# A change to a kernel

A Trainium2 kernel in Tile. Each change is traced through the code before it is run; then its result is given, and at the end why.

## The inputs

The reference program's inputs, by name, type and shape:

~~~text
x: float32 [32, 128, 128]
ctx_1024: float32 [32, 128, 128]
L0_xattn_Wq: float32 [128, 128]
L0_xattn_bq: float32 [128]
L0_xattn_Wk: float32 [128, 128]
L0_xattn_bk: float32 [128]
L0_xattn_Wv: float32 [128, 128]
L0_xattn_bv: float32 [128]
L0_xattn_Wo: float32 [128, 128]
L0_xattn_bo: float32 [128]
L0_ffn_conf_w: float32 [8, 128]
L0_ffn_conf_b: float32 [8]
L0_ffn_gate_w: float32 [8, 512, 128]
L0_ffn_up_w: float32 [8, 512, 128]
L0_ffn_down_w: float32 [8, 128, 512]
L0_ffn_wealth: float32 [8]
~~~

## The kernel

This version passes the check below.

~~~python
from contextlib import ExitStack
import concourse.bass as bass
import concourse.tile as tile
from concourse import mybir
from concourse._compat import with_exitstack
from concourse.bass import ds
from concourse.masks import make_identity
F32 = mybir.dt.float32
FR = mybir.dt.float32r
BF = mybir.dt.bfloat16
I32 = mybir.dt.int32
AF = mybir.ActivationFunctionType
ALU = mybir.AluOpType
AX = mybir.AxisListType
PSUM = bass.MemoryType.PSUM
DRAM = bass.MemoryType.DRAM
NB, P, D = 32, 128, 128
H, DH = 16, 8
E, FF = 8, 512
NC = FF // P
E, FF = 8, 512
NC = FF // P
GS = [8, 8, 8, 8]
TT = 256
CAP = NB * P + TT
PADROW = E * CAP
RW = D + E + 1
EPS = 1e-5
GU = 2 * FF
WW = GU + NC * D
NTILES = (2 * NB * P + E * (TT - 1)) // TT
class Background:
    def __init__(self):
        self.q = []
    def add(self, gen):
        self.q.append(gen)
    def step(self, n=1):
        while n and self.q:
            try:
                next(self.q[0])
                n -= 1
            except StopIteration:
                self.q.pop(0)
    def drain(self):
        while self.q:
            self.step()
@with_exitstack
def build(ctx, tc, x_d, ctxT_d, wqkv_d, wo_d, woT_d, brow_d, bo_d, borow_d, confw_d,
          confb_d, wealth_d, w_d, out):
    nc = tc.nc
    V, S, GP, PE, SP = nc.vector, nc.scalar, nc.gpsimd, nc.tensor, nc.sync
    ET = mybir.EngineType
    ctx.enter_context(tc.manual_schedule(engines={ET.PE, ET.DVE, ET.Activation, ET.SP}))
    cp = ctx.enter_context(tc.tile_pool(name="c", bufs=1))
    dp = ctx.enter_context(tc.tile_pool(name="d", bufs=1, space=DRAM))
    pp = ctx.enter_context(tc.tile_pool(name="p", bufs=8, space=PSUM))
    wp = ctx.enter_context(tc.tile_pool(name="w", bufs=2))
    def bank():
        return pp.tile([P, 512], F32, tag="ps", name="ps", bufs=8)
    def C(shape, dt, name):
        return cp.tile(shape, dt, name=name, tag=name)
    def T(shape, name, bufs=2, dt=F32, tag=None):
        return wp.tile(shape, dt, name=name, tag=tag or name, bufs=bufs)
    S.preload_act_table_set("natural_log_exp_and_others")
    XS = dp.tile([PADROW + TT, RW], F32, name="XS")
    bg = Background()
    xg, cg = {}, {}
    def load_x(b0, b1):
        t = C([P, b1 - b0, D], F32, f"x{b0}")
        SP.dma_start(t, x_d[b0:b1].rearrange("b p h -> p b h"))
        for b in range(b0, b1):
            xg[b] = t[:, b - b0, :]
    def load_c(b0, b1):
        t = T([P, 4 * P], "cT", 3)
        SP.dma_start(t[:, :(b1 - b0) * P], ctxT_d[:, b0 * P:b1 * P])
        for b in range(b0, b1):
            cg[b] = t[:, (b - b0) * P:(b - b0 + 1) * P]
    def load(name, shape, src):
        t = C(shape, F32, name)
        SP.dma_start(t, src)
        return t
    load_x(0, 2)
    wqkv = load("wqkv", [P, 3 * D], wqkv_d)
    confw = load("confw", [E, D], confw_d)
    braw = load("braw", [P, 3 * D], brow_d)
    load_c(0, 2)
    woT = load("woT", [P, D], woT_d)
    wo = C([P, D + E], F32, "wo")
    SP.dma_start(wo[:, :D], wo_d)
    boraw = C([P, D + E], F32, "boraw")
    SP.dma_start(boraw[:, :D], borow_d)
    bo = load("bo", [P, 1], bo_d)
    load_x(2, 8)
    load_c(2, 4)
    confb = load("confb", [P, E], confb_d)
    wealth = load("wealth", [P, E], wealth_d)
    ident = C([P, P], F32, "ident")
    make_identity(nc, ident)
    ones = C([P, P], BF, "ones")
    GP.memset(ones, 1.0)
    b3 = C([P, 3 * D], BF, "b3")
    GP.memset(b3, 0.0)
    brow = C([P, 3 * D + E], BF, "brow")
    GP.memset(brow, 0.0)
    GP.memset(brow[96:97, 0:256], 1.0)
    neg1 = C([P, 1], F32, "neg1")
    GP.memset(neg1, -1.0)
    bo3 = C([P, D + E], BF, "bo3")
    GP.memset(bo3, 0.0)
    tri = C([P, P], F32, "tri")
    GP.memset(tri, 1.0)
    GP.affine_select(out=tri, in_=tri, compare_op=ALU.is_ge, fill=0.0, base=0,
                     pattern=[[1, P]], channel_multiplier=-1)
    it_i = C([P, 64], I32, "it_i")
    GP.iota(it_i, pattern=[[1, 64]], base=0, channel_multiplier=0)
    ids = C([P, NB], I32, "ids")
    GP.iota(ids, pattern=[[P, NB]], base=0, channel_multiplier=1)
    def rsqrt(y, a, v):
        V.tensor_scalar(y.bitcast(I32), v.bitcast(I32), -0.5, 1597463007.0, ALU.mult, ALU.add)
        yield
        for _ in range(3):
            V.tensor_tensor(a, y, y, ALU.mult)
            yield
            V.scalar_tensor_tensor(a, a, -0.5, v, ALU.mult, ALU.mult)
            yield
            V.scalar_tensor_tensor(y, a, 1.5, y, ALU.add, ALU.mult)
            yield
    ln1 = {}
    def norm1(b0, b1, here):
        n = b1 - b0
        nm, m2, r, a = (C([P, n], F32, f"{k}{b0}") for k in ("l1nm", "l1m2", "l1r", "l1a"))
        if here:
            for i in range(n):
                bst = T([P, 6], "bst", 2)
                mv = T([P, 2], "mv", 2)
                V.bn_stats(bst, xg[b0 + i])
                V.bn_aggr(mv, bst)
                V.tensor_scalar(nm[:, i:i + 1], mv[:, 0:1], -1.0, None, ALU.mult)
                V.tensor_scalar(m2[:, i:i + 1], mv[:, 1:2], EPS, None, ALU.add)
        else:
            for i in range(n):
                S.activation(T([P, D], "junk", 2), xg[b0 + i], AF.Identity, accum_out=nm[:, i:i + 1])
                yield
            V.tensor_scalar(nm, nm, -1.0 / D, None, ALU.mult)
            yield
            for i in range(n):
                S.activation(T([P, D], "junk", 2), xg[b0 + i], AF.Square, bias=nm[:, i:i + 1],
                             accum_out=m2[:, i:i + 1])
                yield
            V.tensor_scalar(m2, m2, 1.0 / D, EPS, ALU.mult, ALU.add)
            yield
        yield from rsqrt(r, a, m2)
        V.tensor_tensor(nm, nm, r, ALU.mult)
        yield
        V.tensor_tensor(m2, m2, r, ALU.mult)
        yield
        for i in range(n):
            ln1[b0 + i] = (r[:, i:i + 1], nm[:, i:i + 1], m2[:, i:i + 1])
    for _ in norm1(0, 2, True):
        pass
    def split3(f, raw, n):
        a0 = T([P, 3 * D], "ex", 2, BF)
        a1 = T([P, 3 * D], "kv", 2, BF)
        r1 = T([P, 3 * D], "m")
        V.tensor_copy(a0[:, :n], raw)
        V.tensor_tensor(r1[:, :n], raw, a0[:, :n], ALU.subtract)
        V.tensor_copy(a1[:, :n], r1[:, :n])
        V.tensor_copy(f[0:1, :], a0[0:1, :n])
        V.tensor_copy(f[32:33, :], a1[32:33, :n])
        V.tensor_tensor(f[64:65, :], r1[64:65, :n], a1[64:65, :n], ALU.subtract)
    split3(b3, braw, 3 * D)
    V.tensor_copy(brow[0:96, 0:256], b3[0:96, 0:256])
    V.tensor_copy(brow[0:96, 264:392], b3[0:96, 256:384])
    cmean = C([E, 1], F32, "cmean")
    V.tensor_reduce(cmean, confw, AX.X, ALU.add)
    cwc = C([E, D], F32, "cwc")
    V.tensor_scalar(cmean, cmean, 1.0 / D, None, ALU.mult)
    V.tensor_scalar(cwc, confw, cmean, None, ALU.subtract)
    ps = bank()
    PE.transpose(ps[:, :E], cwc, ident[:E, :E])
    wq = C([P, D + E], F32, "wq")
    V.tensor_copy(wq[:, D:], ps[:, :E])
    V.tensor_copy(wq[:, :D], wqkv[:, 0:D])
    def late_setup():
        ps = bank()
        PE.matmul(ps[:, :E], lhsT=woT, rhs=wq[:, D:], start=True, stop=True)
        V.tensor_copy(wo[:, D:], ps[:, :E])
        borep = T([P, P], "ex")
        V.tensor_copy(borep, bo.to_broadcast([P, P]))
        ps = bank()
        PE.matmul(ps[:, :E], lhsT=borep, rhs=wq[:, D:], start=True, stop=True)
        V.tensor_copy(boraw[:, D:], ps[:, :E])
        split3(bo3, boraw, D + E)
    stri = C([P, P], BF, "stri")
    it = C([P, 64], F32, "it")
    code = C([P, E], F32, "code")
    ebase = C([P, E], F32, "ebase")
    thr = C([P, E, 16], F32, "thr")
    thr0 = C([P, E, 16], F32, "thr0")
    pad = C([P, 2, RW], F32, "pad")
    pid = C([P, 2], I32, "pid")
    zr = C([P, 2, D], F32, "zr")
    base = [C([P, E], BF, "base0")]
    done = C([P, E], F32, "done")
    def later_setup():
        GP.memset(pad, 0.0)
        GP.iota(pid, pattern=[[P, 2]], base=NB * P, channel_multiplier=1)
        GP.memset(zr, 0.0)
        GP.memset(base[0], 0.0)
        GP.memset(done, 0.0)
        SP.dma_start(out[NB * P:NB * P + TT, :].rearrange("(a p) h -> p a h", p=P), zr)
        V.tensor_tensor(stri, tri, ident, ALU.subtract)
        yield
        V.tensor_copy(it, it_i)
        yield
        V.tensor_scalar(code, it[:, :E], -1.0, float(E), ALU.mult, ALU.add)
        yield
        V.tensor_scalar(ebase, it[:, :E], float(CAP), None, ALU.mult)
        yield
        V.tensor_scalar(thr, it[:, 0:16].unsqueeze(1).to_broadcast([P, E, 16]), float(TT), float(TT),
                        ALU.mult, ALU.add)
        yield
        V.tensor_scalar(thr0, thr, float(TT), None, ALU.subtract)
        yield
        V.tensor_copy(pad[:, :, RW - 1:RW].bitcast(I32), pid.unsqueeze(2))
        pad_rows(XS[PADROW:PADROW + TT, :])
        yield
    st = {}
    grp = {}
    for g, n in enumerate(GS):
        for i in range(n):
            grp[sum(GS[:g]) + i] = (g, i)
    x1g, lgg, ssg, m2g, rtg, posg, cnt = {}, {}, {}, {}, {}, {}, {}
    def xn_act(b):
        while b not in ln1:
            bg.step()
        r, nmr, _ = ln1[b]
        xn = T([P, D], "xn")
        S.activation(xn, xg[b], AF.Identity, bias=nmr, scale=r)
        st[b] = dict(xn=xn)
    def xn_T(b):
        ps = bank()
        PE.transpose(ps[:, :P], st[b]["xn"], ident)
        xnT = T([P, P], "xnT")
        S.copy(xnT, ps[:, :P])
        st[b]["xnT"] = xnT
    def qkv(b):
        d = st[b]
        pa = bank()
        c = cg[b]
        PE.matmul(pa[:, 0:392], lhsT=ones, rhs=brow, start=True, stop=False)
        PE.matmul(pa[:, 0:128], lhsT=c, rhs=wqkv[:, D:2 * D], start=False, stop=False)
        PE.matmul(pa[:, 264:392], lhsT=c, rhs=wqkv[:, 2 * D:3 * D], start=False, stop=False)
        PE.matmul(pa[:, 128:264], lhsT=d["xnT"], rhs=wq, start=False, stop=True)
        ex = T([P, 256], "ex")
        S.activation(ex, pa[:, 0:256], AF.Exp, bias=neg1)
        vc = T([P, E + D], "vc", 6)
        S.copy(vc, pa[:, 256:392])
        kq = T([P, 256], "kq", 3)
        V.scalar_tensor_tensor(kq, ex, 1.0, pa[:, 0:256], ALU.min, ALU.max)
        kv = T([P, DH, H, DH], "kv")
        GP.tensor_tensor(
            kv, vc[:, E:].rearrange("p (h k) -> p h k", h=H).unsqueeze(1).to_broadcast([P, DH, H, DH]),
            kq[:, 0:128].rearrange("p (h d) -> p d h", h=H).unsqueeze(3).to_broadcast([P, DH, H, DH]),
            ALU.mult)
        d.update(vc=vc, kq=kq, kv=kv)
    def zsum(b):
        d = st[b]
        pz = bank()
        PE.matmul(pz[:, :P], lhsT=d["kq"][:, 128:256], rhs=tri, start=True, stop=True)
        y0 = T([P, P], "y0", 4)
        S.activation(y0, pz[:, :P], AF.Ln)
        S.activation(y0, y0, AF.Exp, scale=-1.0)
        d.update(pz=pz, y0=y0)
    def zfix(b):
        d = st[b]
        a = T([P, P], "za")
        V.scalar_tensor_tensor(a, d["pz"][:, :P], -1.0, d["y0"], ALU.mult, ALU.mult)
        d.update(za=a)
    def sums(b, i):
        d = st[b]
        kv = d["kv"].rearrange("p d h k -> p (d h k)")
        if i == 0:
            d["m"] = T([P, DH, H, DH], "m")
        m = d["m"]
        ps = bank()
        PE.matmul(ps, lhsT=tri, rhs=kv[:, 512 * i:512 * i + 512], start=True, stop=True)
        q = d["kq"][:, 128:256].rearrange("p (h d) -> p d h", d=DH)[:, 4 * i:4 * i + 4, :]
        V.tensor_tensor(m[:, 4 * i:4 * i + 4], ps.rearrange("p (d h k) -> p d h k", h=H, k=DH),
                        q.unsqueeze(3).to_broadcast([P, 4, H, DH]), ALU.mult)
    def half(b):
        m = st[b]["m"]
        V.tensor_tensor(m[:, 0:4], m[:, 0:4], m[:, 4:8], ALU.add)
    def resT(b):
        d = st[b]
        m = d["m"].rearrange("p d h k -> p d (h k)")
        ps = bank()
        for i in range(4):
            PE.matmul(ps[:, :P], lhsT=m[:, i, :], rhs=ident, start=(i == 0), stop=(i == 3))
        d["pr"] = ps
    def oT(b):
        d = st[b]
        t, o = T([P, P], "rt0"), T([P, P], "oT")
        V.tensor_tensor(t, d["pr"][:, :P], d["y0"], ALU.mult)
        V.scalar_tensor_tensor(o, d["za"], 2.0, t, ALU.add, ALU.mult)
        d["oT"] = o
    def proj(b):
        d = st[b]
        pw = bank()
        PE.matmul(pw[:, :D + E], lhsT=ones, rhs=bo3, start=True, stop=False)
        PE.matmul(pw[:, :D + E], lhsT=d["oT"], rhs=wo, start=False, stop=True)
        d["pw"] = pw
    def resid(b):
        d = st.pop(b)
        pw = d["pw"]
        g, i = grp[b]
        if i == 0:
            x1g[g] = T([P, GS[g], D], "x1")
            lgg[g] = T([P, GS[g], E], "lg")
            ssg[g] = T([P, GS[g]], "ss")
            m2g[g] = T([P, GS[g]], "m2")
        V.scalar_tensor_tensor(x1g[g][:, i, :], pw[:, :D], 1.0, xg[b], ALU.mult, ALU.add,
                               accum_out=ssg[g][:, i:i + 1])
        V.tensor_scalar(ssg[g][:, i:i + 1], ssg[g][:, i:i + 1], -1.0 / D, None, ALU.mult)
        V.scalar_tensor_tensor(lgg[g][:, i, :], d["vc"][:, :E], ln1[b][2], pw[:, D:D + E], ALU.mult, ALU.add)
        S.activation(T([P, D], "junk", 2), x1g[g][:, i, :], AF.Square, bias=ssg[g][:, i:i + 1],
                     accum_out=m2g[g][:, i:i + 1])
    def bc(ap, n):
        return ap.unsqueeze(2).to_broadcast([P, n, E])
    def eb(ap, n):
        return ap.unsqueeze(1).to_broadcast([P, n, E])
    def route(g):
        G = GS[g]
        b0 = sum(GS[:g])
        x1, lg, nm, m2 = x1g.pop(g), lgg.pop(g), ssg.pop(g), m2g.pop(g)
        q = SP.dma_start(out[b0 * P:(b0 + G) * P, :].rearrange("(b p) h -> p b h", p=P), x1)
        tc.declare_no_dep(q.ins, group="add", reason="other tokens")
        r, a = T([P, G], "l2r"), T([P, G], "l2a")
        V.tensor_scalar(m2, m2, 1.0 / D, EPS, ALU.mult, ALU.add)
        yield
        yield from rsqrt(r, a, m2)
        V.tensor_tensor(nm, nm, r, ALU.mult)
        yield
        rt = T([P, G, RW], "rt")
        GP.tensor_copy(rt[:, :, RW - 1:RW].bitcast(I32), ids[:, b0:b0 + G].unsqueeze(2))
        def t3(name, dt=F32):
            return T([P, G, E], name, 2, dt, "r_" + name)
        def t2(name, dt=F32):
            return T([P, G], name, 2, dt, "r_" + name)
        bid = t3("bid")
        V.tensor_tensor(bid, lg, bc(r, G), ALU.mult)
        yield
        V.tensor_tensor(bid, bid, eb(confb, G), ALU.add)
        yield
        S.activation(bid, bid, AF.Exp, scale=-1.0)
        yield
        hs = list(range(G))
        def h1():
            if hs:
                i = hs.pop(0)
                S.activation(rt[:, i, 0:D], x1[:, i, :], AF.Identity, bias=nm[:, i:i + 1], scale=r[:, i:i + 1])
        h1()
        V.tensor_scalar(bid, bid, 1.0, None, ALU.add)
        yield
        V.reciprocal(bid, bid)
        yield
        V.tensor_tensor(bid, bid, eb(wealth, G), ALU.mult)
        yield
        sel, top = [], []
        for k in range(2):
            m = t2(f"m{k}")
            V.tensor_reduce(m, bid, AX.X, ALU.max)
            yield
            h1()
            c = t3("cd")
            V.tensor_tensor(c, bid, bc(m, G), ALU.is_equal)
            yield
            h1()
            V.tensor_tensor(c, c, eb(code, G), ALU.mult)
            yield
            mx = t2("mx")
            V.tensor_reduce(mx, c, AX.X, ALU.max)
            yield
            h1()
            s = t3(f"s{k}")
            V.tensor_tensor(s, c, bc(mx, G), ALU.is_equal)
            yield
            sel.append(s)
            top.append(m)
            if k == 0:
                V.scalar_tensor_tensor(bid, s, -1e30, bid, ALU.mult, ALU.add)
                yield
            h1()
        w1, w2 = t2("w1"), t2("w2")
        V.tensor_tensor(w2, top[1], top[0], ALU.subtract)
        yield
        S.activation(w2, w2, AF.Exp)
        yield
        while hs:
            h1()
            yield
        sb = t3("sb", BF)
        V.tensor_tensor(sb, sel[0], sel[1], ALU.add)
        yield
        cum = T([P, G + 1, E], "cum", 2, BF)
        V.tensor_copy(cum[:, 0, :], base[g])
        yield
        for i in range(G):
            V.tensor_tensor(cum[:, i + 1, :], cum[:, i, :], sb[:, i, :], ALU.add)
            yield
        base.append(cum[:, G, :])
        ps = bank()
        PE.matmul(ps[:, 0:G * E], lhsT=stri, rhs=sb.rearrange("p g e -> p (g e)"), start=True, stop=False)
        PE.matmul(ps[:, 0:G * E], lhsT=ones, rhs=cum[:, 0:G, :].rearrange("p g e -> p (g e)"),
                  start=False, stop=True)
        PE.matmul(ps[:, G * E:G * E + E], lhsT=ones, rhs=cum[:, G, :], start=True, stop=True)
        V.tensor_scalar(w1, w2, 1.0, None, ALU.add)
        yield
        V.reciprocal(w1, w1)
        yield
        pos = t3("pos")
        V.tensor_tensor(pos, ps[:, 0:G * E].rearrange("p (g e) -> p g e", e=E), eb(ebase, G), ALU.add)
        yield
        n = T([P, E], "cnt", 2)
        V.tensor_copy(n, ps[:, G * E:G * E + E])
        yield
        V.tensor_tensor(w2, w2, w1, ALU.mult)
        yield
        u1, u2, p1, p2 = t3("u1"), t3("u2"), t3("p1"), t3("p2")
        V.tensor_tensor(p1, pos, sel[0], ALU.mult)
        yield
        V.tensor_tensor(p2, pos, sel[1], ALU.mult)
        yield
        V.tensor_tensor(u1, sel[0], bc(w1, G), ALU.mult)
        yield
        V.tensor_tensor(u2, sel[1], bc(w2, G), ALU.mult)
        yield
        pf = T([P, 2, G], "pf")
        posi = T([P, 2, G], "posi", 2, I32)
        V.tensor_reduce(pf[:, 0, :], p1, AX.X, ALU.add)
        yield
        V.tensor_reduce(pf[:, 1, :], p2, AX.X, ALU.add)
        yield
        V.tensor_tensor(rt[:, :, D:D + E], u1, u2, ALU.add)
        yield
        V.tensor_copy(posi, pf)
        yield
        cnt[g], rtg[g], posg[g] = n, rt, posi
    def scatter(b):
        g, i = grp[b]
        for k in range(2):
            q = GP.indirect_dma_start(
                out=XS[:, :], out_offset=bass.IndirectOffsetOnAxis(ap=posg[g][:, k, i:i + 1], axis=0),
                in_=rtg[g][:, i, :], in_offset=None)
            tc.declare_no_dep(q.ins, group="xs", reason="every row is written once")
            tc.declare_no_dep(q.ins, group="ld", reason="rows of later tiles")
            tc.add_to_no_dep_group("xs", q.ins)
    def pad_rows(dst):
        q = SP.dma_start(dst.rearrange("(a p) r -> p a r", p=P), pad)
        tc.declare_no_dep(q.ins, group="xs", reason="rows behind an expert's last")
        tc.declare_no_dep(q.ins, group="ld", reason="rows behind an expert's last")
        tc.add_to_no_dep_group("xs", q.ins)
    plan = {}
    def assign(g, N, last):
        n = cnt[g]
        def t1(name, w=E, dt=F32):
            return T([P, w], name, 1, dt, "a_" + name)
        if last:
            rp = t1("rp")
            V.tensor_tensor(rp, n, ebase, ALU.add)
            yield
            rpi = t1("rpi", E, I32)
            V.tensor_copy(rpi, rp)
            yield
            for e in range(E):
                rv = SP.value_load(rpi[0:1, e:e + 1], min_val=0, max_val=PADROW)
                pad_rows(XS[ds(rv, TT), :])
        cmp_ = T([P, E, 16], "cmp", 1)
        V.tensor_tensor(cmp_, n.unsqueeze(2).to_broadcast([P, E, 16]), thr0 if last else thr,
                        ALU.is_gt if last else ALU.is_ge)
        yield
        av = t1("av")
        V.tensor_reduce(av, cmp_, AX.X, ALU.add)
        yield
        V.tensor_tensor(av, av, done, ALU.subtract)
        yield
        cum = av
        for sh in (1, 2, 4):
            c2 = t1(f"cum{sh}")
            V.tensor_tensor(c2[:, sh:], cum[:, sh:], cum[:, :E - sh], ALU.add)
            V.tensor_copy(c2[:, :sh], cum[:, :sh])
            yield
            cum = c2
        oh = T([P, N, E], f"oh{g}", 1)
        le = T([P, N, E], f"le{g}", 1)
        V.tensor_tensor(le, eb(cum, N), bc(it[:, :N], N), ALU.is_le)
        yield
        bse = t1("bse")
        V.tensor_tensor(bse, done, av, ALU.add)
        yield
        V.tensor_scalar(oh[:, :, 0:1], le[:, :, 0:1], -1.0, 1.0, ALU.mult, ALU.add)
        V.tensor_tensor(oh[:, :, 1:], le[:, :, :E - 1], le[:, :, 1:], ALU.subtract)
        yield
        V.tensor_tensor(bse, bse, cum, ALU.subtract)
        yield
        e_f = t1("ef", N)
        V.tensor_reduce(e_f, le, AX.X, ALU.add)
        yield
        V.scalar_tensor_tensor(bse, bse, float(TT), ebase, ALU.mult, ALU.add)
        yield
        V.tensor_tensor(le, oh, eb(bse, N), ALU.mult)
        yield
        row = t1("row", N)
        V.tensor_reduce(row, le, AX.X, ALU.add)
        yield
        V.scalar_tensor_tensor(row, it[:, :N], float(TT), row, ALU.mult, ALU.add)
        yield
        reg = T([P, 2, N], f"reg{g}", 1, I32)
        if last:
            inv = t1("inv", N)
            V.tensor_scalar(inv, e_f, float(E), float(PADROW), ALU.is_equal, ALU.mult)
            yield
            V.tensor_tensor(row, row, inv, ALU.add)
            yield
            V.tensor_scalar(row, row, float(PADROW), None, ALU.min)
            V.tensor_scalar(e_f, e_f, float(E - 1), None, ALU.min)
            yield
        else:
            al = t1("al")
            V.tensor_reduce(al, oh.rearrange("p t e -> p e t"), AX.X, ALU.add)
            yield
            V.tensor_tensor(done, done, al, ALU.add)
            yield
        V.tensor_scalar(reg[:, 1, :], e_f, float(WW), None, ALU.mult)
        V.tensor_copy(reg[:, 0, :], row)
        yield
        plan[g] = (reg, oh)
    tiles = {}
    def t_load(t, reg, oh, i):
        rv = SP.value_load(reg[0:1, 0, i:i + 1], min_val=0, max_val=PADROW)
        ev = SP.value_load(reg[0:1, 1, i:i + 1], min_val=0, max_val=(E - 1) * WW)
        wt = T([P, WW], "wt", 3)
        SP.dma_start(wt, w_d[:, ds(ev, WW)])
        xs = T([P, 2, RW], "xs", 4)
        q = SP.dma_start(xs, XS[ds(rv, TT), :].rearrange("(a p) r -> p a r", p=P))
        tc.add_to_no_dep_group("ld", q.ins)
        tiles[t] = dict(wt=wt, xs=xs, oh=oh[:, i, :])
    def t_in(t):
        z = tiles[t]
        xs, wt = z["xs"], z["wt"]
        ps = bank()
        for a in range(2):
            PE.transpose(ps[:, a * P:(a + 1) * P], xs[:, a, 0:D], ident)
        xh, xl = T([P, TT], "xh", 2, FR), T([P, TT], "xl", 2, FR)
        S.copy(xh, ps[:, :TT])
        V.tensor_tensor(xl, ps[:, :TT], xh.bitcast(F32), ALU.subtract)
        z.update(xh=xh, xl=xl, wh=T([P, GU], "wh", 2, FR), wl=T([P, GU], "wl", 2, FR),
                 hT=T([P, NC, TT], "hT"))
    def t_split(t, i):
        z = tiles[t]
        o = slice(512 * i, 512 * i + 512)
        S.copy(z["wh"][:, o], z["wt"][:, o])
        V.tensor_tensor(z["wl"][:, o], z["wt"][:, o], z["wh"][:, o].bitcast(F32), ALU.subtract)
    def t_weight(t):
        z = tiles[t]
        wm, w = T([P, 2, E], "wm"), T([P, 2], "wsel", 3)
        V.tensor_tensor(wm, z["xs"][:, :, D:D + E], z["oh"].unsqueeze(1).to_broadcast([P, 2, E]), ALU.mult)
        V.tensor_reduce(w, wm, AX.X, ALU.add)
        z["w"] = w
    def t_gu(t, c):
        z = tiles[t]
        ps = bank()
        for j in range(2):
            o = ps[:, j * TT:(j + 1) * TT]
            s = slice(256 * c + P * j, 256 * c + P * j + P)
            PE.matmul(o, lhsT=z["wh"][:, s], rhs=z["xh"], start=True, stop=False)
            PE.matmul(o, lhsT=z["wh"][:, s], rhs=z["xl"], start=False, stop=False)
            PE.matmul(o, lhsT=z["wl"][:, s], rhs=z["xh"], start=False, stop=True)
        sg = T([P, TT], "sg", 3)
        S.activation(sg, ps[:, 0:TT], AF.Silu)
        V.tensor_tensor(z["hT"][:, c, :], sg, ps[:, TT:2 * TT], ALU.mult)
    def t_down(t, c):
        z = tiles[t]
        if c == 0:
            z["py"] = bank()
        for a in range(2):
            PE.matmul(z["py"][:, a * P:(a + 1) * P], lhsT=z["hT"][:, c, a * P:(a + 1) * P],
                      rhs=z["wt"][:, GU + c * D:GU + (c + 1) * D],
                      start=(c == 0 and a == 0), stop=(c == NC - 1), skip_group_check=True)
    def t_out(t):
        z = tiles.pop(t)
        y = T([P, 2, D], "y", 3)
        for a in range(2):
            S.activation(y[:, a, :], z["py"][:, a * P:(a + 1) * P], AF.Copy, scale=z["w"][:, a:a + 1])
        for a in range(2):
            q = GP.indirect_dma_start(
                out=out, out_offset=bass.IndirectOffsetOnAxis(ap=z["xs"][:, a, RW - 1:RW].bitcast(I32), axis=0),
                in_=y[:, a, :], in_offset=None, compute_op=ALU.add)
            tc.declare_no_dep(q.ins, group=f"add{t}", reason="other tokens")
            tc.add_to_no_dep_group(f"add{t}", q.ins)
            tc.add_to_no_dep_group("add", q.ins)
    load_c(4, 8)
    load_x(8, 16)
    L1 = [(2, 8), (8, 16), (16, 24), (24, 32)]
    ready = []
    xn_act(0)
    xn_T(0)
    NS1 = sum(GS[:-1]) - 7
    for m in range(NB + 4):
        def live(k):
            return 0 <= m - k < NB
        if m == 0:
            for _ in norm1(2, 8, True):
                pass
            bg.add(later_setup())
        if m + 1 < NB:
            xn_act(m + 1)
        if live(4):
            resid(m - 4)
            g, i = grp[m - 4]
            if i == GS[g] - 1:
                bg.add(route(g))
                def then(g=g):
                    ready.extend(b for b in grp if grp[b][0] == g)
                    if g == len(GS) - 2:
                        yield from assign(g, NS1, False)
                    yield
                bg.add(then())
        bg.step(1)
        if live(3):
            oT(m - 3)
        bg.step(1)
        if live(0):
            qkv(m)
        bg.step(2)
        if m == 0:
            late_setup()
        if live(1):
            sums(m - 1, 0)
            bg.step(2)
            sums(m - 1, 1)
            bg.step(1)
            half(m - 1)
        bg.step(2)
        if live(2):
            resT(m - 2)
        if live(1):
            zsum(m - 1)
        bg.step(1)
        if m + 1 < NB:
            xn_T(m + 1)
        if live(3):
            proj(m - 3)
        bg.step(1)
        if live(1):
            zfix(m - 1)
        bg.step(1)
        if m in (1, 4, 17):
            b0 = {1: 8, 4: 16, 17: 24}[m]
            bg.add(norm1(b0, b0 + 8, False))
            if b0 + 16 <= NB:
                load_x(b0 + 8, b0 + 16)
        if m % 4 == 1 and m + 7 + 4 <= NB:
            load_c(m + 7, m + 11)
        if ready:
            scatter(ready.pop(0))
    g1, g2 = len(GS) - 2, len(GS) - 1
    def tail():
        while ready:
            scatter(ready.pop(0))
            yield
        yield from assign(g2, NTILES - NS1, True)
    bg.add(tail())
    while g1 not in plan:
        bg.step()
    def ld(t):
        if t >= NTILES:
            return
        g, i = (g1, t) if t < NS1 else (g2, t - NS1)
        while g not in plan:
            bg.step()
        t_load(t, *plan[g], i)
    ld(0)
    ld(1)
    t_in(0)
    t_split(0, 0)
    t_split(0, 1)
    t_weight(0)
    for t in range(NTILES):
        ld(t + 2)
        n = t + 1 < NTILES
        t_gu(t, 0)
        bg.step(4)
        if t > 0:
            t_down(t - 1, 3)
            t_out(t - 1)
        if n:
            t_split(t + 1, 0) if t + 1 in tiles and "wh" in tiles[t + 1] else None
        t_gu(t, 1)
        bg.step(4)
        t_down(t, 0)
        if n:
            t_in(t + 1)
            t_split(t + 1, 0)
        t_gu(t, 2)
        bg.step(4)
        t_down(t, 1)
        if n:
            t_split(t + 1, 1)
            t_weight(t + 1)
        t_gu(t, 3)
        bg.step(4)
        t_down(t, 2)
    t_down(NTILES - 1, 3)
    t_out(NTILES - 1)
def layout(a):
    import numpy as np
    A = np.ascontiguousarray
    f = "L0_ffn_"
    t = "L0_xattn_"
    rep = lambda v: A(np.broadcast_to(v, (P, v.shape[-1])))
    return dict(
        x=a["x"],
        ctxT=A(a["ctx_1024"].reshape(NB * P, D).T),
        wqkv=A(np.concatenate([a[t + "Wq"], a[t + "Wk"], a[t + "Wv"]], 1)),
        wo=a[t + "Wo"],
        woT=A(a[t + "Wo"].T),
        brow=rep(np.concatenate([a[t + "bk"], a[t + "bq"], a[t + "bv"]])),
        bo=A(a[t + "bo"].reshape(D, 1)),
        borow=rep(a[t + "bo"]),
        confw=a[f + "conf_w"],
        confb=rep(a[f + "conf_b"]),
        wealth=rep(a[f + "wealth"]),
        w=A(np.concatenate([
            np.stack([a[f + "gate_w"].reshape(E, NC, P, D), a[f + "up_w"].reshape(E, NC, P, D)], 2)
            .transpose(4, 0, 1, 2, 3).reshape(D, E, GU),
            a[f + "down_w"].transpose(0, 2, 1).reshape(E, NC, P, D).transpose(2, 0, 1, 3).reshape(P, E, NC * D),
        ], 2).reshape(P, E * WW)),
    )
def kernel(**inputs):
    import numpy as np
    import concourse.bacc as bacc
    from concourse.bass_utils import run_bass_kernel_spmd
    arrays = layout({k: np.asarray(v) for k, v in inputs.items()})
    nc = bacc.Bacc("TRN2", target_bir_lowering=False, num_devices=1)
    ins, args = {}, []
    for n, v in arrays.items():
        ins[f"in_{n}_dram"] = np.ascontiguousarray(v)
        args.append(nc.dram_tensor(f"in_{n}_dram", v.shape, mybir.dt.from_np(v.dtype), kind="ExternalInput").ap())
    out = nc.dram_tensor("out_0_dram", (NB * P + TT, D), F32, kind="ExternalOutput").ap()
    with tile.TileContext(nc) as tc:
        build(tc, *args, out)
    r = run_bass_kernel_spmd(nc, [ins], core_ids=[0])
    return r.results[0]["out_0_dram"][:NB * P].reshape(NB, P, D)
~~~

## The check

Each version is built for the chip and then run in the instruction-level simulator with its race detector on. The run must end, and the outputs must be finite and agree with the reference within bounds. A version can fail by a data race, a semaphore race, a deadlock, NaN or inf, wrong values, a read of memory that it has not written, or a refusal by the build. The simulator fills memory that was never written with NaN and refuses most reads of bytes that still belong to an earlier tile. Tile gives a tile its slot at its first write; tiles of one tag take their slots in the order in which the code first writes them, while other ready work may be reordered; a deadlock over slots is found when the kernel is built.

## Change 1, to the kernel above

~~~diff
--- before.py
+++ after.py
@@ -50,7 +50,7 @@
     nc = tc.nc
     V, S, GP, PE, SP = nc.vector, nc.scalar, nc.gpsimd, nc.tensor, nc.sync
     ET = mybir.EngineType
-    ctx.enter_context(tc.manual_schedule(engines={ET.PE, ET.DVE, ET.Activation, ET.SP}))
+    ctx.enter_context(tc.manual_schedule(engines={ET.PE, ET.DVE, ET.Activation, ET.Pool, ET.SP}))
     cp = ctx.enter_context(tc.tile_pool(name="c", bufs=1))
     dp = ctx.enter_context(tc.tile_pool(name="d", bufs=1, space=DRAM))
     pp = ctx.enter_context(tc.tile_pool(name="p", bufs=8, space=PSUM))
@@ -259,10 +259,12 @@
         kq = T([P, 256], "kq", 3)
         V.scalar_tensor_tensor(kq, ex, 1.0, pa[:, 0:256], ALU.min, ALU.max)
         kv = T([P, DH, H, DH], "kv")
-        GP.tensor_tensor(
-            kv, vc[:, E:].rearrange("p (h k) -> p h k", h=H).unsqueeze(1).to_broadcast([P, DH, H, DH]),
-            kq[:, 0:128].rearrange("p (h d) -> p d h", h=H).unsqueeze(3).to_broadcast([P, DH, H, DH]),
-            ALU.mult)
+        vb = vc[:, E:].rearrange("p (h k) -> p h k", h=H).unsqueeze(1).to_broadcast([P, 4, H, DH])
+        kb = kq[:, 0:128].rearrange("p (h d) -> p d h", h=H)
+        for i in range(2):
+            GP.tensor_tensor(kv[:, 4 * i:4 * i + 4], vb,
+                             kb[:, 4 * i:4 * i + 4].unsqueeze(3).to_broadcast([P, 4, H, DH]), ALU.mult)
+            scatter_next()
         d.update(vc=vc, kq=kq, kv=kv)
     def zsum(b):
         d = st[b]
@@ -341,7 +343,7 @@
         yield from rsqrt(r, a, m2)
         V.tensor_tensor(nm, nm, r, ALU.mult)
         yield
-        rt = T([P, G, RW], "rt")
+        rt = T([P, G, RW], "rt", 3)
         GP.tensor_copy(rt[:, :, RW - 1:RW].bitcast(I32), ids[:, b0:b0 + G].unsqueeze(2))
         def t3(name, dt=F32):
             return T([P, G, E], name, 2, dt, "r_" + name)
@@ -436,7 +438,7 @@
         V.tensor_tensor(u2, sel[1], bc(w2, G), ALU.mult)
         yield
         pf = T([P, 2, G], "pf")
-        posi = T([P, 2, G], "posi", 2, I32)
+        posi = T([P, 2, G], "posi", 3, I32)
         V.tensor_reduce(pf[:, 0, :], p1, AX.X, ALU.add)
         yield
         V.tensor_reduce(pf[:, 1, :], p2, AX.X, ALU.add)
@@ -446,15 +448,20 @@
         V.tensor_copy(posi, pf)
         yield
         cnt[g], rtg[g], posg[g] = n, rt, posi
-    def scatter(b):
+    def scatter(b, k):
         g, i = grp[b]
-        for k in range(2):
-            q = GP.indirect_dma_start(
-                out=XS[:, :], out_offset=bass.IndirectOffsetOnAxis(ap=posg[g][:, k, i:i + 1], axis=0),
-                in_=rtg[g][:, i, :], in_offset=None)
-            tc.declare_no_dep(q.ins, group="xs", reason="every row is written once")
-            tc.declare_no_dep(q.ins, group="ld", reason="rows of later tiles")
-            tc.add_to_no_dep_group("xs", q.ins)
+        q = GP.indirect_dma_start(
+            out=XS[:, :], out_offset=bass.IndirectOffsetOnAxis(ap=posg[g][:, k, i:i + 1], axis=0),
+            in_=rtg[g][:, i, :], in_offset=None)
+        tc.declare_no_dep(q.ins, group="xs", reason="every row is written once")
+        tc.declare_no_dep(q.ins, group="ld", reason="rows of later tiles")
+        tc.add_to_no_dep_group("xs", q.ins)
+    def scatter_next():
+        if ready:
+            scatter(*ready.pop(0))
+    def apart():
+        GP.memset(T([P, 1], "apart", 1), 0.0)
+    ready = []
     def pad_rows(dst):
         q = SP.dma_start(dst.rearrange("(a p) r -> p a r", p=P), pad)
         tc.declare_no_dep(q.ins, group="xs", reason="rows behind an expert's last")
@@ -593,6 +600,8 @@
         for a in range(2):
             S.activation(y[:, a, :], z["py"][:, a * P:(a + 1) * P], AF.Copy, scale=z["w"][:, a:a + 1])
         for a in range(2):
+            if a:
+                apart()
             q = GP.indirect_dma_start(
                 out=out, out_offset=bass.IndirectOffsetOnAxis(ap=z["xs"][:, a, RW - 1:RW].bitcast(I32), axis=0),
                 in_=y[:, a, :], in_offset=None, compute_op=ALU.add)
@@ -602,7 +611,6 @@
     load_c(4, 8)
     load_x(8, 16)
     L1 = [(2, 8), (8, 16), (16, 24), (24, 32)]
-    ready = []
     xn_act(0)
     xn_T(0)
     NS1 = sum(GS[:-1]) - 7
@@ -621,7 +629,7 @@
             if i == GS[g] - 1:
                 bg.add(route(g))
                 def then(g=g):
-                    ready.extend(b for b in grp if grp[b][0] == g)
+                    ready.extend((b, k) for b in grp if grp[b][0] == g for k in range(2))
                     if g == len(GS) - 2:
                         yield from assign(g, NS1, False)
                     yield
@@ -662,12 +670,11 @@
                 load_x(b0 + 8, b0 + 16)
         if m % 4 == 1 and m + 7 + 4 <= NB:
             load_c(m + 7, m + 11)
-        if ready:
-            scatter(ready.pop(0))
     g1, g2 = len(GS) - 2, len(GS) - 1
     def tail():
         while ready:
-            scatter(ready.pop(0))
+            scatter_next()
+            apart()
             yield
         yield from assign(g2, NTILES - NS1, True)
     bg.add(tail())
~~~

### Trace

1. The hunks in order.
 - `manual_schedule` gains `ET.Pool`, so Pool work keeps its traced order.
 - In `qkv`, the `kv` product becomes two `[P,4,H,DH]` halves, each followed by `scatter_next()`.
 - Tag `rt` goes from 2 to 3 slots.
 - Tag `posi` goes from 2 to 3 slots.
 - `scatter(b, k)` now issues one indirect DMA. `scatter_next`, `apart` (tag `apart`, 1 slot, `[P,1]`) and an earlier `ready` are new.
 - `t_out` puts `apart()` between its two accumulating DMAs.
 - The later `ready = []` goes.
 - `ready` holds `(b,k)` pairs, 16 per group.
 - The scatter at the end of each `m` goes. `tail` issues one `k` per step and then `apart()`.

2. Operands of the halves. `kb` is `[P,8,16]`; its slice `4*i:4*i+4` with `unsqueeze(3)` gives `[P,4,16,8]`, matching `vb` and `kv[:, 4*i:4*i+4]`. The halves cover d 0..3 and 4..7, all of the tile. `vc` and `kq` are SBUF tiles made by `T`, so the rule that GpSimd cannot touch PSUM is kept. `sums` reads `kv` only after both writes are traced. Closed.

3. Names. `ready`, `scatter_next` and `apart` are closure names bound before the first `qkv(0)`. At m=0 `ready` is empty and nothing is popped. Closed.

4. Does an in-order Pool queue wait on something behind it?
 - `kv(m)` needs the slot of `kv(m-2)`, whose last reader `sums(m-2, 1)` is traced at m-1. No cycle.
 - A scatter needs `rt` and `posi`, and `ready` is extended only by `then`, queued behind `route(g)`. Their writers are traced earlier.
 - `apart` is a write with no reader, so its single slot is freed by earlier Pool work.
 - `y` (3 slots) and `xs` (4) are freed by `t_out`, traced before the tile that needs the slot.

5. Slots of `rt`, which needs the step counts. With `live(1)` true, each `m` runs 1+1+2+2+1+2+1+1+1 = 12 background steps; without `live(1)`, 9. `route` yields 1+10+1 (12), bid work to 18, the two k rounds to 29, `w2` to 31, `sb` and `cum` to 41, and the rest to 54. `nine` calls of `h1` empty `hs` of 8, so `while hs` adds none. Step 55 runs `then`.
 - route(0) is added at m=11; 55 = 48+7, so group 0 is ready inside m=15, after `qkv(15)`.
 - norm1(24,32) is added at the end of m=17 and takes 8+1+8+1+10+2 = 30 steps, to step 6 of m=20. route(1) then runs 6+48+1: ready at the first step of m=25, before `qkv(25)`.
 - route(2) is added at m=27: ready at step 7 of m=31, after `qkv(31)`.
 - route(3) is added at m=35.

6. Scatters now: group 0 at m=16..23, group 1 at m=25..31, which is blocks 8..14. `qkv` stops at m=31, so block 15 and all of blocks 16..23 remain in `ready`. `rt(3)` takes the slot of `rt(0)`, drained by m=23; with two slots it would need `rt(1)`, whose last scatter waits in `tail`. Three slots close the deadlock for `rt` and likewise `posi`.

7. Space: 8·137·4 = 4384 bytes more for `rt` and 64 for `posi`. The large tags (`wt` 18432, `wh`/`wl` 16384, `kv` and `m` 8192 each, x 16384) leave the total far below 208 KiB. Closed.

8. Do the loads of XS still follow the scatters they need? `assign(2)` needs about 18 steps after m=31 step 7, so `plan[2]` exists at m=33. After the loop, `while g1 not in plan` does nothing. route(3) has had 9 of its steps. Then `ld(0)` and `ld(1)` are traced, then `ld(2)` at t=0.

9. When does `tail` begin? Group 3's `then` is at step 55 of its route, i.e. 46 steps after the loop. Each tile runs 16, so that is step 14 of t=2. Two steps remain in t=2: block 15, k=0 and k=1. Blocks 16..23 take the 16 steps of t=3. So `ld(0)`..`ld(4)` are traced with blocks 0..14 scattered, and `ld(5)` with 0..15.

10. What orders those loads with the late scatters? `add_to_no_dep_group("ld", q.ins)` marks the load, and the scatter says `declare_no_dep(q.ins, group="ld", reason="rows of later tiles")`. No edge runs from load to later scatter, and a load cannot wait for a writer traced behind it. The stated reason must hold by data.

11. Does it hold? The plan's `cnt[2]` counts blocks 0..23, and a tile is planned for each full 256 rows of an expert, up to `NS1` = 17 tiles. A block makes 256 rows over 8 experts, 32 each on average. By block 14 an expert holds about 480 rows. Tile 1 of an expert covers its rows 256..511, reaching into blocks 15 or 16. With balanced routing expert 0 has two or three tiles, so `ld(1)` reads rows only the tail writes.

12. Compare the passing code: it scattered one block per m at 15..22, 25..32 and 33..35, reaching block 18, with blocks 19 and 20 in t=2. It also left blocks behind, so tolerance there came from the counts. For two-tile experts 19 blocks hold about 608 rows, enough for tile 1; 15 blocks are not. The margin shrinks by four blocks.

13. Could Pool run the late scatters early now? They stand behind `t_out(0)` at t=1 and `t_out(1)` at t=2 in Pool's order. Those wait for `y`, computed from loaded tiles 0 and 1. So block 15 cannot land before tiles 0 and 1 are read and used. Only skewed counts could save it: an expert 0 owning about 85 rows or more per block, or few enough to plan no tile past block 14. The router inputs are not printed.

14. What is met first? XS rows not yet written are NaN. `pad_rows` at setup covers only `XS[PADROW:...]`. The load reads these rows before the Pool scatter comes. A write of the same rows that is not ordered after its load is a race too, but its second access comes later.

15. `apart` in `t_out`: the two DMAs share group `add{t}` and touch other tokens; a memset between them changes no bytes they use. Closed.

16. Weighing: shapes, slots, space and deadlock close. The fault is the removal of the scatters at m=32..35 together with in-order Pool: loads of the first tiles precede scatters of blocks 15..23. It depends on expert counts, and is expected for near-balanced ones. The forecast is NaN from unwritten XS rows, ahead of a race report on the same rows.

Verdict before the run: it produces NaN or inf (chance of passing: 36 in 100).

### Result

The version passed the check.

## Why change 1 passed

A near version deadlocked:

~~~text
DeadlockException: Deadlock detected!
Tile rt_2622 (needed by I-2623, InstTensorCopy from kernel.py::347) is waiting for a slot of tag 'rt' (without tag= or offset=, a tile's tag is its name) of pool 'w' (bufs=2); all of that tag's slots are held by rt_1649, rt_2116.
Tile wt_2721 (needed by I-2722, InstDMACopy from kernel.py::550) is waiting for a slot of tag 'wt' (without tag= or offset=, a tile's tag is its name) of pool 'w' (bufs=3); all of that tag's slots are held by wt_2543, wt_2565, wt_2605.
If the tiles on a line above must be live at the same time, raise bufs= for their tag or give some of them another tag.
  line 758, in kernel: with tile.TileContext(nc) as tc:
~~~

From that version to this one:

~~~diff
--- before.py
+++ after.py
@@ -344,5 +344,5 @@
         V.tensor_tensor(nm, nm, r, ALU.mult)
         yield
-        rt = T([P, G, RW], "rt")
+        rt = T([P, G, RW], "rt", 3)
         GP.tensor_copy(rt[:, :, RW - 1:RW].bitcast(I32), ids[:, b0:b0 + G].unsqueeze(2))
         def t3(name, dt=F32):
@@ -439,5 +439,5 @@
         yield
         pf = T([P, 2, G], "pf")
-        posi = T([P, 2, G], "posi", 2, I32)
+        posi = T([P, 2, G], "posi", 3, I32)
         V.tensor_reduce(pf[:, 0, :], p1, AX.X, ALU.add)
         yield
~~~

The place most likely to break is the first write of group 3's `rt`, `GP.tensor_copy(rt[:, :, RW - 1:RW].bitcast(I32), ...)`. With Pool in traced order, nine steps of route(3) run at m=35, so this write, in step 13, falls in t=0, after `ld(2)`. By then blocks 0 to 14 are scattered; block 15, the last reader of group 1's `rt`, waits for `tail`, traced later on the same queue. With two slots, `rt_2622` needs the one held by `rt_1649` (likely group 1; `rt_2116` group 2), and Pool waits on work behind it. ACT also writes `rt` through `h1`, so the tile pipeline stops; `wt_2721` is likely a consequence. `T([P, G, RW], "rt", 3)` gives group 3 the slot of group 0, drained by m=23. `posi` has the same readers, but its first write, in step 54 (t=2), is on the Vector queue, and no Pool work traced ahead of block 15's scatters waits for it; that two slots there would deadlock is not shown (not run alone). The deciding rule, that a slot is granted at first write while Pool keeps its traced order, comes from the task's rules and `manual_schedule`; the message confirms the holders.

The unordered XS loads are held right only by the row counts, likely those of the test inputs; no printed line orders them.

On a chip. No chip run of this version is shown, and a pass in the simulator leaves that open.

The trace in hindsight. Step 11 went wrong: "With balanced routing expert 0 has two or three tiles". Balanced routing was assumed, and step 16 made it "expected", with no printed router data. Balanced counts give expert 0 768 rows by block 23, hence three tiles, and `ld(2)` would read rows up to 767. In the original kernel, blocks 0 to 18 (about 608 rows) are scattered before that load, and nothing orders the rest. That kernel passes, so balanced counts were already doubtful. Step 12 saw the gap and named the counts as its cover; skewed counts, left as the exception in step 13, are the likely reading. About 85 rows per block for expert 0 would cover `ld(0)` to `ld(4)` by block 14, but step 13's bound is too low: `ld(5)`, traced with blocks 0 to 15 scattered, would read rows up to 1535 of that expert and need about 96 per block. This stays an inference. The counts of steps 5, 6, 8 and 9 are correct, and step 6 names the deadlock on `rt` that the near version met; its "likewise `posi`" does not follow, since the writer of `posi` is not on the Pool queue. The second fault, the NaN and race on XS rows, did not appear in the passing version, though its lack of ordering remains.

To carry over. When a queue is switched to traced order, find for each reused slot the last reader's place in that order against the next tile's first write. When a load relies on a data-dependent no-dependency claim, test an assumed distribution against the passing kernel before forecasting from it.
